# A change to a kernel

A Trainium2 kernel in raw Bass. Each change is traced through the code before it is run; then its result is given, and at the end why.

## The inputs

From the reference program:

~~~python
kernel_name = 'mk_conv_attn_hybrid_d2_conv_nchw384_r4_d7ed9b'
~~~

The reference program's inputs, by name, type and shape:

~~~text
x: float32 [16, 96, 16, 16]
L0_conv_w_i2s: float32 [192, 96, 1, 3]
L0_conv_w_s2s: float32 [192, 48, 1, 3]
L0_conv_w_skip: float32 [96, 48, 1, 1]
L0_conv_b_skip: float32 [96]
L1_attn_Wq: float32 [6, 96, 16]
L1_attn_Wk: float32 [6, 96, 16]
L1_attn_Wv: float32 [6, 96, 16]
L1_attn_Wp: float32 [96, 96]
L1_attn_bp: float32 [96]
L1_ffn_gate_w: float32 [96, 4]
L1_ffn_gate_b: float32 [4]
L1_ffn_w1: float32 [4, 96, 384]
L1_ffn_b1: float32 [4, 384]
L1_ffn_w2: float32 [4, 384, 96]
L1_ffn_b2: float32 [4, 96]
~~~

## The kernel

This version passes the check below. Parts that the changes do not touch are left out, as marked.

~~~python
from contextlib import ExitStack
import concourse.bass as bass
from concourse import mybir
F32 = mybir.dt.float32
F32R = mybir.dt.float32r
BF16 = mybir.dt.bfloat16
ALU = mybir.AluOpType
ACT = mybir.ActivationFunctionType
AX = mybir.AxisListType
B, C, ROWS, W = 16, 96, 16, 16
FEAT = 48
PADW = W + 1
HPADW = W + 2
GATE_M = 64 + FEAT
HALF = B // 2
HC = HALF * W
HEADS, HS = 6, 16
VW = 32
VB = 3 * VW + HS
TT = 128
SPB = 4
BT = SPB * TT
NBLK = B * ROWS * W // BT
STEPS = 2 * ROWS
E, HID = 4, 384
NCH = E * HID // 128
CPE = HID // 128
SCALE = float(C) ** -0.5
GATE_STEPS = 14
HG = (3, 2)
UNITS = [(a, t, h) for a in range(2) for t in range(2) for h in range(0, HEADS, HG[t])]
NU = len(UNITS)
TILE_END = [1 + max(u for u, (a, t, _) in enumerate(UNITS) if 2 * a + t == s) for s in range(SPB)]
FILL = [16, 3, 3, 2, 3, 3, 2, 2, 2, 0]
TAIL = SPB * NCH - sum(FILL)
TAIL_EARLY = min(TAIL, 9)
PT_ON_ACT = (1, 2, 4, 6, 8, 9)
EARLY_T0, EARLY_XT = 1, 4
def hybrid_kernel(nc, x, w_input, w_state, b_skip, wq, wk, wv, wp, bp,
                  gate_w, gate_b, w1, b1, w2, b2, ident, ident_bf, causal_bf, lower, out):
    with ExitStack() as ctx:
        def sb(name, shape, dt=F32):
            return ctx.enter_context(nc.sbuf_tensor(name, shape, dt))
        def bank(name):
            return ctx.enter_context(nc.psum_tensor(name, [128, 512], F32))
        def sem(name):
            return ctx.enter_context(nc.semaphore(name))
# ... lines 48 to 61 left out
        whi = sb("whi", [C, 2 * C + 128], F32R)
        wlo = sb("wlo", [C, 2 * C + 128], F32R)
# ... lines 64 to 97 left out
        x1hi = sb("x1hi", [C, BT], F32R)
        x1lo = sb("x1lo", [C, BT], F32R)
        x1f = sb("x1f", [C, BT])
        q_cur = sb("q_cur", [C, 2, BT], F32R)
        q_st = sb("q_st", [C, 2, BT], F32R)
        k_cur = sb("k_cur", [C, 2, BT], F32R)
        k_bd = sb("k_bd", [C, 2, 2, 2, 3, 2 * TT], F32R)
# ... lines 105 to 139 left out
        M = bank("M")
        A = bank("A")
        S = [bank("S0"), bank("S1")]
        T = bank("T")
        F = [bank("F0"), bank("F1"), bank("F2")]
        G = F + [A]
        L1 = [F[0], A, F[1], F[2]]
        L2 = [F[0], F[2], F[1], F[2]]
        K = [M, T]
        def last_chunk(bank):
            return max(c for c in range(NCH) if L1[c % 4] is bank)
# ... lines 151 to 154 left out
        q_ready = sem("q_ready")
        k_ready = sem("k_ready")
# ... lines 157 to 168 left out
        t0_done = sem("t0_done")
        x1hi_done = sem("x1hi_done")
        qhi_done = sem("qhi_done")
        khi_done = sem("khi_done")
        v_done = sem("v_done")
        exp_done = sem("exp_done")
# ... lines 175 to 183 left out
        ln1_aggr = sem("ln1_aggr")
        xh_done = sem("xh_done")
        x1lo_done = sem("x1lo_done")
        qlo_done = sem("qlo_done")
        klo_done = sem("klo_done")
        max_done = sem("max_done")
        rden_done = sem("rden_done")
# ... lines 191 to 193 left out
        ln2_aggr = sem("ln2_aggr")
        xh2_done = sem("xh2_done")
        x2lo_done = sem("x2lo_done")
        route_dve = sem("route_dve")
        comb = sem("comb")
        scaled = sem("scaled")
        rs1_step = sem("rs1_step")
        rs2_step = sem("rs2_step")
        tb_done = sem("tb_done")
        x1f_done = sem("x1f_done")
        t1p_done = sem("t1p_done")
        w_input_in = sem("w_input_in")
        w_rec_in = sem("w_rec_in")
        x_in = [sem(f"x_in{i}") for i in range(4)]
        w_in = sem("w_in")
        w1_in = sem("w1_in")
        t_staged = sem("t_staged")
        q_in = [sem("q_in0"), sem("q_in1")]
        q_in_first = [sem("q_in_first0"), sem("q_in_first1")]
        kbd_in = [[sem(f"kbd_in{a}{g}") for g in range(2)] for a in range(2)]
        y_out = sem("y_out")
        zeroed = sem("zeroed")
        w_dve = sem("w_dve")
        w_act = sem("w_act")
        W_REC, W_QK, W_ALL = 4, 5, 10
        N_WIN = 14
        block = ctx.enter_context(nc.Block())
        def x_row(r0):
            return x_pad[:, bass.ds(r0 * (B * PADW), B * PADW)].rearrange("p (b w) -> p b w", w=PADW)
        KBD = 6 * 16
        TRI = 3 * HS
        def out_parts(slot):
            return [divmod(i, NCH) for i in range(sum(FILL[:slot]), sum(FILL[:slot + 1]))]
        def wait_alone(eng, semaphore, value):
            if not isinstance(value, int):
                value = eng.snap(eng.to_reg(value))
            eng.wait_ge(zeroed, 5)
            eng.wait_ge(semaphore, value)
        def as_f32(ap):
            return ap.bitcast(F32)
        def queries_taken(eng, n, g):
            if isinstance(n, int) and n == 0:
                eng.wait_ge(q_in_first[g], 32)
            else:
                eng.wait_ge(q_in[g], 32 * n)
        def load_queries(eng, g, taken):
            for part in range(2):
                eng.dma_start(as_f32(q_st[part * TRI:(part + 1) * TRI, g, :]),
                              as_f32(q_cur[g * TRI:(g + 1) * TRI, part, :])).then_inc(taken[g], 16)
        @block.sync
        def _(sp):
            row = B * PADW
            sp.dma_start(win_sb[:], w_input).then_inc(w_input_in, 16)
            for i, (r0, r1) in enumerate(((0, 2), (2, 4), (4, 10), (10, ROWS))):
                sp.dma_start(x_pad[:, r0 * row:r1 * row], x[:, r0 * row:r1 * row]).then_inc(x_in[i], 16)
                if i == 0:
                    sp.dma_start(wst_sb[:], w_state).then_inc(w_rec_in, 16)
                if i == 1:
                    sp.dma_start(bsk_sb[:], b_skip).then_inc(w_rec_in, 16)
                if i == 3:
                    for dst, src in ((id_sb[:], ident), (idb_sb[:], ident_bf), (causal_sb[:], causal_bf),
                                     (lower_sb[:], lower), (wraw[:, 0:C], wq), (wraw[:, C:2 * C], wk),
                                     (wraw[:, 2 * C:], gate_w), (wv_sb[:], wv), (wp_sb[:], wp), (bp_sb[:], bp),
                                     (gb_sb[:], gate_b), (b1_sb[:], b1), (b2_sb[:], b2), (w2_sb[:], w2)):
                        sp.dma_start(dst, src).then_inc(w_in, 16)
                    sp.dma_start(w1raw, w1).then_inc(w1_in, 16)
            def stage(n):
                sp.dma_start(t_st[:], t_cm[:, bass.ds(n * BT, BT)]).then_inc(t_staged, 16)
            def load_keys(a, g):
                cols = slice(a * 2 * TT, (a + 1) * 2 * TT)
                for i in range(3):
                    h = 3 * g + i
                    rows_h = slice(h * HS, (h + 1) * HS)
                    upper, lower_ = slice(i * HS, (i + 1) * HS), slice(TRI + i * HS, TRI + (i + 1) * HS)
                    sp.dma_start(as_f32(k_bd[upper, a, :, g, i, :]), as_f32(k_cur[rows_h, :, cols])
                                 ).then_inc(kbd_in[a][g], 16)
                    sp.dma_start(as_f32(k_bd[lower_, a, 0, g, i, :]), as_f32(k_cur[rows_h, 0, cols])
                                 ).then_inc(kbd_in[a][g], 16)
            def store_y(n):
                wait_alone(sp, comb, 16 * n + 16)
                sp.dma_start(out[bass.ds(n, 1)].rearrange("a p s c -> p (a s) c"), y_sb[:]).then_inc(y_out, 16)
            def body(n, first=False, store=True, more=True):
                if first:
                    sp.wait_ge(klo_done, 1)
                    load_keys(0, 0)
                    load_keys(0, 1)
                else:
                    wait_alone(sp, scores_ready, NU * n)
                    wait_alone(sp, qlo_done, n + 1)
                    load_queries(sp, 0, q_in)
                    load_queries(sp, 1, q_in)
                    wait_alone(sp, klo_done, n + 1)
                    load_keys(0, 0)
                    load_keys(0, 1)
                if store:
                    store_y(n - 2)
                load_keys(1, 0)
                load_keys(1, 1)
                if more:
                    wait_alone(sp, tt_ready, n + 2)
                    stage(n + 2)
            sp.wait_ge(zeroed, 5)
            sp.wait_ge(t_half, STEPS)
            stage(1)
            body(0, first=True, store=False)
            body(1, store=False)
            with sp.Fori(2, NBLK - 2) as n:
                body(n)
            for n in range(NBLK - 2, NBLK):
                body(n, more=False)
            store_y(NBLK - 2)
            for s0, s1 in ((0, SPB - 1), (SPB - 1, SPB)):
                sp.wait_ge(comb, 16 * (NBLK - 1) + 4 * s1)
                sp.dma_start(out[NBLK - 1, :, s0:s1], y_sb[:, s0:s1]).then_inc(y_out, 16)
            sp.wait_ge(y_out, 16 * (NBLK + 1))
        @block.gpsimd
        def _(pool):
            nc.gpsimd.memset(h_pad[:], 0.0).then_inc(zeroed, 1)
            nc.gpsimd.memset(c2[:], 0.0).then_inc(zeroed, 1)
            nc.gpsimd.memset(as_f32(k_bd[:]), 0.0).then_inc(zeroed, 1)
            nc.gpsimd.memset(v_cur[:], 0.0).then_inc(zeroed, 1)
            nc.gpsimd.memset(nhalf[:], -0.5).then_inc(zeroed, 1)
            pool.wait_ge(zeroed, 5)
            def rstd1(n):
                wait_alone(pool, ln1_aggr, 4 * n + 4)
                nc.gpsimd.tensor_scalar(ve1[:], mv1[:, :, 1], 1e-5, None, ALU.add).then_inc(rs1_step, 1)
                pool.wait_ge(rs1_step, 2 * n + 1)
                nc.gpsimd.tensor_tensor(rs1[:], ve1[:], nhalf[:], ALU.pow).then_inc(rs1_step, 1)
            def rstd2(n, s):
                wait_alone(pool, ln2_aggr, 4 * n + s + 1)
                nc.gpsimd.tensor_scalar(ve2[:, s:s + 1], mv2[:, s, 1:2], 1e-5, None, ALU.add).then_inc(rs2_step, 1)
                pool.wait_ge(rs2_step, 8 * n + 2 * s + 1)
                nc.gpsimd.tensor_tensor(rs2[:, s:s + 1], ve2[:, s:s + 1], nhalf[:, 0:1], ALU.pow).then_inc(rs2_step, 1)
            def residual(n):
                pool.wait_ge(t0_done, n + 1)
                nc.gpsimd.tensor_tensor(tb[:], t0[:], bp_sb[:].unsqueeze(1).to_broadcast((128, SPB, C)),
                                        ALU.add).then_inc(tb_done, 1)
            def scale(n, u):
                wait_alone(pool, rden_done, NU * n + u + 1)
                _, t, _ = UNITS[u]
                nk = TT * (t + 1)
                for i in range(HG[t]):
                    p = p_sb[:, u % 3, i * nk:(i + 1) * nk]
                    last = nc.gpsimd.tensor_scalar(p, p, rden[:, u % 3, i:i + 1], 1.0, ALU.mult, ALU.mult)
                last.then_inc(scaled, 1)
            def x1_whole(n):
                wait_alone(pool, x1lo_done, n + 1)
                nc.gpsimd.tensor_tensor(x1f[:], as_f32(x1hi[:]), as_f32(x1lo[:]), ALU.add).then_inc(x1f_done, 1)
            def keep_t1(n, first):
                wait_alone(pool, t1_done, 4 * n + 4)
                if not first:
                    wait_alone(pool, comb, 16 * n)
                nc.gpsimd.tensor_copy(t1p[:], t1[:]).then_inc(t1p_done, 1)
            def body(n, first=False, last=False):
                scale(n, 0)
                for j in range(NU):
                    if j + 1 < NU:
                        scale(n, j + 1)
                    if j == EARLY_T0 + 1 and not last:
                        rstd1(n + 1)
                    for s in range(SPB - 1):
                        if j == TILE_END[s] + 1:
                            rstd2(n, s)
                rstd2(n, SPB - 1)
                keep_t1(n, first)
                if not last:
                    residual(n + 1)
                    x1_whole(n + 1)
            pool.wait_ge(w_in, 16 * N_WIN)
            rstd1(0)
            residual(0)
            x1_whole(0)
            pool.wait_ge(qlo_done, 1)
            load_queries(nc.gpsimd, 0, q_in_first)
            load_queries(nc.gpsimd, 1, q_in_first)
            body(0, first=True)
            with pool.Fori(1, NBLK - 1) as n:
                body(n)
            body(NBLK - 1, last=True)
        def take_pt(eng, n, u, first=False):
            t = UNITS[u][1]
            w = HG[t] * (t + 1) * TT
            eng.wait_ge(pt_ready, NU * n + u + 1)
            if u >= 2 or not first:
                eng.wait_ge(av_ready, NU * n + u - 1)
            copy = nc.scalar.copy if u in PT_ON_ACT else nc.vector.tensor_copy
            copy(pt_sb[:, u % 2, 0:w], T[:, 0:w]).then_inc(pt_done, 1)
        @block.scalar
        def _(act):
            def cell_gates(m, hb, src):
                act.wait_ge(gates_ready, m + 1)
                v = src[:, 0:2 * HC].rearrange("p (c n) -> p c n", c=2)
                nc.scalar.activation(t_fg[:, hb], v[64:64 + FEAT], ACT.Tanh, scale=0.5).then_inc(gates_tanh, 1)
                nc.scalar.activation(t_ig[:, hb], v[0:FEAT], ACT.Tanh, scale=0.5).then_inc(gates_tanh, 1)
            def cell_out(m, hb):
                act.wait_ge(cell_dve, 5 * m + 4)
                nc.scalar.activation(tc_sb[:, hb], c4[:, hb], ACT.Tanh, scale=0.25).then_inc(cell_tanh, 1)
            def rec0(it):
                for q in range(4):
                    m = 4 * it + q
                    cell_gates(m, q % 2, G[q])
                    cell_out(m, q % 2)
            rec0(0)
            with act.Fori(1, ROWS // 2) as it:
                rec0(it)
            act.wait_ge(w_in, 16 * N_WIN)
            nc.scalar.copy(whi[:], wraw[:]).then_inc(w_act, 1)
            def take_t0(n, first=False):
                act.wait_ge(tt_ready, n + 1)
                if not first:
                    act.wait_ge(tb_done, n)
                nc.scalar.copy(t0[:], M[:, 0:SPB * C].rearrange("p (s c) -> p s c", s=SPB)).then_inc(t0_done, 1)
            def take_x1(n):
                act.wait_ge(xt_ready, n + 1)
                nc.scalar.copy(x1hi[:], M[0:C, :]).then_inc(x1hi_done, 1)
            def take_q(n):
                act.wait_ge(q_ready, n + 1)
                nc.scalar.mul(q_cur[:, 0, :], S[0][0:C, :], SCALE).then_inc(qhi_done, 1)
            def take_k(n):
                act.wait_ge(k_ready, n + 1)
                nc.scalar.copy(k_cur[:, 0, :], S[1][0:C, :]).then_inc(khi_done, 1)
            def take_v(n):
                act.wait_ge(v_ready, n + 1)
                nc.scalar.copy(v_cur[:, :, :, 0:3 * VW].rearrange("p s b (u w) -> p s b u w", w=VW)[..., 0:HS],
                               M[:, 0:SPB * C].rearrange("p (s b u d) -> p s b u d", s=SPB, b=2, u=3)
                               ).then_inc(v_done, 1)
            def exps(n, u, first=False):
                act.wait_ge(max_done, NU * n + u + 1)
                if u >= 3 or not first:
                    act.wait_ge(pt_ready, NU * n + u - 2)
                _, t, _ = UNITS[u]
                nk = TT * (t + 1)
                for i in range(HG[t]):
                    last = nc.scalar.activation(p_sb[:, u % 3, i * nk:(i + 1) * nk], S[u % 2][:, i * nk:(i + 1) * nk],
                                                ACT.Exp, bias=nmax[:, u % 3, i:i + 1],
                                                accum_out=den[:, u % 3, i:i + 1])
                last.then_inc(exp_done, 1)
            def heads_out(n, s, first=False):
                act.wait_ge(av_ready, NU * n + TILE_END[s])
                if s or not first:
                    act.wait_ge(proj_ready, 4 * n + s)
                nc.scalar.copy(o_t[:], A[0:C, 0:TT]).then_inc(ot_done, 1)
            def body(n, first=False, last=False):
                if not first:
                    act.wait_ge(route_dve, GATE_STEPS * (n - 1) + 3)
                    nc.scalar.activation(ge[:], gd[:], ACT.Exp).then_inc(route_exp, 1)
                exps(n, 0, first)
                take_v(n)
                exps(n, 1, first)
                for j in range(NU):
                    for s in range(SPB - 1):
                        if j == TILE_END[s]:
                            heads_out(n, s, first)
                    if j in PT_ON_ACT:
                        take_pt(act, n, j, first)
                    if j + 2 < NU:
                        exps(n, j + 2, first)
                    if j == EARLY_T0 and not last:
                        take_t0(n + 1)
                    if j == EARLY_XT and not last:
                        take_x1(n + 1)
                heads_out(n, SPB - 1, first)
                if not last:
                    for per_sample in kbd_in:
                        for taken in per_sample:
                            act.wait_ge(taken, KBD * (n + 1))
                    for g in range(2):
                        queries_taken(act, n, g)
                    take_q(n + 1)
                    take_k(n + 1)
                act.wait_ge(x2t_ready, n + 1)
                nc.scalar.copy(x2hi[:], T[0:C, :]).then_inc(x2hi_done, 1)
                if not first:
                    act.wait_ge(y_ready, 4 * n)
                for c in range(NCH):
                    act.wait_ge(hid_ready, NCH * n + c + 1)
                    nc.scalar.activation(hid[:, c, :], L1[c % 4][:], ACT.Gelu, bias=b1_sb[:, c:c + 1]
                                         ).then_inc(gelu_done, 1)
                    if c == 3:
                        act.wait_ge(route_ready, n + 1)
                        nc.scalar.copy(gt_sb[:], M[0:E, :]).then_inc(route_copied, 1)
            take_t0(0, first=True)
            take_x1(0)
            take_k(0)
            take_q(0)
            nc.scalar.copy(b2t[:], b2_sb[:]).then_inc(w_act, 1)
            act.wait_ge(w1_in, 16)
            nc.scalar.copy(w1hi[:], w1raw).then_inc(w_act, 1)
            body(0, first=True)
            with act.Fori(1, NBLK - 1) as n:
                body(n)
            body(NBLK - 1, last=True)
            act.wait_ge(route_dve, GATE_STEPS * (NBLK - 1) + 3)
            nc.scalar.activation(ge[:], gd[:], ACT.Exp).then_inc(route_exp, 1)
        @block.vector
        def _(dve):
            V = nc.vector
            steps = [0]
            def setup_step(ins):
                steps[0] += 1
                ins.then_inc(w_dve, 1)
            dve.wait_ge(w_input_in, 16)
            setup_step(V.tensor_tensor(wi_sb[:, 1], wi_sb[:, 1], wim_sb[:], ALU.mult))
            dve.wait_ge(w_rec_in, 16 * 2)
            setup_step(V.tensor_scalar(wsa_sb[:], wsa_sb[:], 0.5, None, ALU.mult))
            setup_step(V.tensor_scalar(wsb_sb[:], wsb_sb[:], 0.5, None, ALU.mult))
            setup_step(V.scalar_tensor_tensor(wsk_sb[:], wsk_sb[:], 0.5, wskm_sb[:], ALU.mult, ALU.mult))
            dve.wait_ge(zeroed, 2)
            def split_qk_weights():
                dve.wait_ge(w_act, 1)
                setup_step(V.tensor_tensor(wlo[:], wraw[:], as_f32(whi[:]), ALU.subtract))
            def split_expert_weights():
                setup_step(V.memset(as_f32(ones2[:]), 1.0))
                dve.wait_ge(w_act, 2)
                setup_step(V.tensor_tensor(b2l[:], b2_sb[:], as_f32(b2t[:]), ALU.subtract))
                setup_step(V.tensor_scalar(b2p[:], as_f32(b2t[:]), id_sb[0:2, 0:1], None, ALU.mult))
                dve.wait_ge(w_act, 3)
                setup_step(V.tensor_tensor(w1lo[:], w1raw, as_f32(w1hi[:]), ALU.subtract))
                dve.wait_ge(w_dve, W_ALL - 1)
                setup_step(V.scalar_tensor_tensor(b2hl[:], b2l[:], id_sb[0:2, 1:2], b2p[:], ALU.mult, ALU.add))
                assert steps[0] == W_ALL
            def cell(m, hb):
                dve.wait_ge(gates_tanh, 2 * m + 1)
                V.tensor_scalar(g1[:, hb], t_fg[:, hb, 1], 1.0, None, ALU.add).then_inc(cell_dve, 1)
                V.scalar_tensor_tensor(fc[:, hb], t_fg[:, hb, 0], 1.0, c2[:, hb], ALU.add, ALU.mult).then_inc(cell_dve, 1)
                dve.wait_ge(gates_tanh, 2 * m + 2)
                dve.wait_ge(cell_dve, 5 * m + 1)
                V.scalar_tensor_tensor(ig[:, hb], t_ig[:, hb, 1], 1.0, g1[:, hb], ALU.add, ALU.mult).then_inc(cell_dve, 1)
                dve.wait_ge(cell_dve, 5 * m + 3)
                V.tensor_tensor(c4[:, hb], fc[:, hb], ig[:, hb], ALU.add).then_inc(cell_dve, 1)
                dve.wait_ge(cell_dve, 5 * m + 4)
                V.tensor_scalar(c2[:, hb], c4[:, hb], 0.5, None, ALU.mult).then_inc(cell_dve, 1)
            def cell_h(m, hb, first=False):
                dve.wait_ge(cell_tanh, m + 1)
                if not first:
                    dve.wait_ge(skip_ready, m - 1)
                o = t_ig[:, hb, 0].rearrange("p (b w) -> p b w", w=W)
                t = tc_sb[:, hb].rearrange("p (b w) -> p b w", w=W)
                bs = slice(hb * HALF, (hb + 1) * HALF)
                V.scalar_tensor_tensor(h_pad[0:FEAT, bs, 1:1 + W], o, 1.0, t, ALU.add, ALU.mult).then_inc(h_ready, 1)
                V.scalar_tensor_tensor(h_pad[64:64 + FEAT, bs, 0:W], o, 1.0, t, ALU.add, ALU.mult).then_inc(h_ready, 1)
            def add_skip(m, hb, row):
                dve.wait_ge(skip_ready, m + 1)
                bs = slice(hb * HALF, (hb + 1) * HALF)
                dst = t_cm[:].rearrange("p (b t) -> p b t", t=ROWS * W)[:, bs, bass.ds(row * W, W)]
                V.scalar_tensor_tensor(dst, K[hb][0:C, 0:HC].rearrange("p (b w) -> p b w", w=W),
                                       bsk_sb[:, 0:1], x_row(row)[:, bs, 1:], ALU.add, ALU.add).then_inc(t_half, 1)
            def rec0(it, first):
                for q in range(4):
                    m, hb = 4 * it + q, q % 2
                    cell(m, hb)
                    cell_h(m, hb, first=first and q < 2)
                    if q >= 2 or not first:
                        add_skip(m - 2, hb, 2 * it + q // 2 - 1)
# ... lines 548 to 556 left out
            def norm1(n):
                dve.wait_ge(t0_done, n + 1)
                for s in range(SPB):
                    V.bn_stats(st1[:, s], t0[:, s]).then_inc(ln1_stats, 1)
                wait_alone(dve, ln1_stats, 4 * n + 4)
                for s in range(SPB):
                    V.bn_aggr(mv1[:, s], st1[:, s]).then_inc(ln1_aggr, 1)
            def normalize1(n):
                dve.wait_ge(rs1_step, 2 * n + 2)
                for s in range(SPB):
                    V.tensor_scalar(xh[:, s], t0[:, s], mv1[:, s, 0:1], rs1[:, s:s + 1],
                                    ALU.subtract, ALU.mult).then_inc(xh_done, 1)
            def x1_rest(n):
                dve.wait_ge(x1hi_done, n + 1)
                V.tensor_tensor(x1lo[:], M[0:C, :], as_f32(x1hi[:]), ALU.subtract).then_inc(x1lo_done, 1)
            def q_rest(n):
                dve.wait_ge(qhi_done, n + 1)
                V.scalar_tensor_tensor(q_cur[:, 1, :], S[0][0:C, :], SCALE, as_f32(q_cur[:, 0, :]), ALU.mult, ALU.subtract
                                       ).then_inc(qlo_done, 1)
            def k_rest(n):
                dve.wait_ge(khi_done, n + 1)
                V.tensor_tensor(k_cur[:, 1, :], S[1][0:C, :], as_f32(k_cur[:, 0, :]), ALU.subtract
                                ).then_inc(klo_done, 1)
            def row_max(n, u):
                _, t, _ = UNITS[u]
                nk = TT * (t + 1)
                dve.wait_ge(scores_ready, NU * n + u + 1)
                V.tensor_reduce(nmax[:, u % 3, 0:HG[t]], S[u % 2][:, 0:HG[t] * nk].rearrange("p (h k) -> p h k", k=nk),
                                AX.X, ALU.max, negate=True).then_inc(max_done, 1)
            def recip(n, u):
                dve.wait_ge(exp_done, NU * n + u + 1)
                hg = HG[UNITS[u][1]]
                V.reciprocal(rden[:, u % 3, 0:hg], den[:, u % 3, 0:hg]).then_inc(rden_done, 1)
            def attn_residual(n, s, first=False):
                dve.wait_ge(proj_ready, 4 * n + s + 1)
                dve.wait_ge(tb_done, n + 1)
                if s == 0 and not first:
                    dve.wait_ge(t1p_done, n)
                V.tensor_tensor(t1[:, s], M[:, 0:C], tb[:, s], ALU.add).then_inc(t1_done, 1)
                dve.wait_ge(t1_done, 4 * n + s + 1)
                V.bn_stats(st2[:, s], t1[:, s]).then_inc(ln2_stats, 1)
                wait_alone(dve, ln2_stats, 4 * n + s + 1)
                V.bn_aggr(mv2[:, s], st2[:, s]).then_inc(ln2_aggr, 1)
            def normalize2(n, s):
                dve.wait_ge(rs2_step, 8 * n + 2 * s + 2)
                V.tensor_scalar(xh2[:, s], t1[:, s], mv2[:, s, 0:1], rs2[:, s:s + 1],
                                ALU.subtract, ALU.mult).then_inc(xh2_done, 1)
            def route(n, part):
                base = GATE_STEPS * n
                ej = (128, SPB, E, E)
# ... lines 607 to 643 left out
            def combine(n, s, first):
                dve.wait_ge(y_ready, 4 * n + s + 1)
                dve.wait_ge(t1p_done, n + 1)
                if s == 0 and not first:
                    dve.wait_ge(y_out, 16 * n)
                for e in range(E):
                    if e:
                        dve.wait_ge(comb, 16 * n + 4 * s + e)
                    V.scalar_tensor_tensor(y_sb[:, s], L2[s][:, e * C:(e + 1) * C], gw[:, s, e:e + 1],
                                           t1p[:, s] if e == 0 else y_sb[:, s], ALU.mult, ALU.add).then_inc(comb, 1)
            def body(n, first=False, second=False, last=False):
                if not first:
                    route(n - 1, 1)
                recip(n, 0)
                if first:
                    row_max(0, 1)
                else:
                    route(n - 1, 2)
                for j in range(NU):
                    if j + 2 < NU:
                        row_max(n, j + 2)
                    if j + 1 < NU:
                        recip(n, j + 1)
                    if j not in PT_ON_ACT:
                        take_pt(dve, n, j, first)
                    if j == EARLY_XT + 1 and not last:
                        x1_rest(n + 1)
                    if not first and j:
                        for s, c in out_parts(j - 1):
                            if c == NCH - 1:
                                combine(n - 1, s, second)
                    if not last:
                        if j == EARLY_T0 + 1:
                            norm1(n + 1)
                        if j == EARLY_T0 + 2:
                            normalize1(n + 1)
                    for s in range(SPB - 1):
                        if j == TILE_END[s] + 1:
                            attn_residual(n, s, first)
                        if j == TILE_END[s] + 2:
                            normalize2(n, s)
                attn_residual(n, SPB - 1)
                if not last:
                    q_rest(n + 1)
                normalize2(n, SPB - 1)
                if not last:
                    k_rest(n + 1)
                dve.wait_ge(x2hi_done, n + 1)
                V.tensor_tensor(x2lo[:], T[0:C, :], as_f32(x2hi[:]), ALU.subtract).then_inc(x2lo_done, 1)
                if not first:
                    for s in range(sum(FILL[:-1]) // NCH, SPB):
                        combine(n - 1, s, second)
                route(n, 0)
                if not last:
                    row_max(n + 1, 0)
                    row_max(n + 1, 1)
# ... lines 700 to 716 left out
        def _(pe):
            mm = nc.tensor.matmul
            def split3(dst, hi_l, lo_l, hi_r, lo_r, stop=True, **kw):
                mm(dst, hi_l, hi_r, start=True, stop=False, **kw)
                mm(dst, hi_l, lo_r, start=False, stop=False, **kw)
                return mm(dst, lo_l, hi_r, start=False, stop=stop, **kw)
            def input_part(m, q, row, ready=False, fresh=False):
                bs = slice(q % 2 * HALF, (q % 2 + 1) * HALF)
                if not fresh:
                    pe.wait_ge(gates_tanh, 2 * m - 6)
                xr = x_row(row)
                for c in range(2):
                    for tap in range(2):
                        last = mm(G[q][0:GATE_M, c * HC:(c + 1) * HC], wi_sb[:, tap, c], xr[:, bs, tap:tap + W],
                                  start=(c == 0 and tap == 0), stop=ready, skip_group_check=True)
                if ready:
                    last.then_inc(gates_ready, 1)
            def state_part(m, q):
                bs = slice(q % 2 * HALF, (q % 2 + 1) * HALF)
                pe.wait_ge(h_ready, 2 * m - 2)
                for c in range(2):
                    d = G[q][0:GATE_M, c * HC:(c + 1) * HC]
                    mm(d, wsa_sb[:, c], h_pad[:, bs, 0:W], start=False, stop=False, skip_group_check=True)
                    last = mm(d, wsb_sb[:, c], h_pad[:, bs, 2:2 + W], start=False, stop=True, skip_group_check=True)
                last.then_inc(gates_ready, 1)
            def skip(m, hb, fresh=False):
                bs = slice(hb * HALF, (hb + 1) * HALF)
                if not fresh:
                    pe.wait_ge(t_half, m - 1)
                mm(K[hb][0:C, 0:HC], wsk_sb[:], h_pad[:, bs, 1:1 + W], start=True, stop=True).then_inc(skip_ready, 1)
            def half_step(m, q, row, fresh=False, more=True):
                state_part(m, q)
                skip(m - 2, q % 2, fresh)
                if more:
                    input_part(m + 2, (q + 2) % 4, row + 1)
            pe.wait_ge(w_dve, 1)
            pe.wait_ge(x_in[0], 16)
            for m in range(4):
                input_part(m, m, m // 2, ready=m < 2, fresh=True)
            pe.wait_ge(w_dve, W_REC)
            pe.wait_ge(zeroed, 2)
# ... lines 758 to 764 left out
                    half_step(4 * it + q, q, 2 * it + q // 2)
            for m in range(STEPS - 4, STEPS):
                half_step(m, m % 4, m // 2, more=m < STEPS - 2)
            def keep_clock(count):
                for _ in range(count):
                    mm(F[0][:, 0:HG[0] * TT], idb_sb[:], causal_sb[:], start=True, stop=True)
            pe.wait_ge(w_in, 16 * N_WIN)
            pe.wait_ge(gates_tanh, 2 * STEPS - 6)
            for hb in range(2):
                keep_clock((6, 8)[hb])
                pe.wait_ge(h_ready, 2 * STEPS - 2 + 2 * hb)
                skip(STEPS - 2 + hb, hb)
            keep_clock(2)
            def tokens_first(n):
                src = t_cm if isinstance(n, int) and n == 0 else t_st
                if src is t_st:
                    pe.wait_ge(t_staged, 16 * n)
                for s in range(SPB):
                    last = nc.tensor.transpose(M[:, s * C:(s + 1) * C], src[:, s * TT:(s + 1) * TT], id_sb[0:C, 0:C])
                last.then_inc(tt_ready, 1)
            def channels_first(n):
                pe.wait_ge(xh_done, 4 * n + 4)
                for s in range(SPB):
                    last = nc.tensor.transpose(M[0:C, s * TT:(s + 1) * TT], xh[:, s], id_sb[:])
                last.then_inc(xt_ready, 1)
            def project_q(n):
                pe.wait_ge(x1lo_done, n + 1)
                split3(S[0][0:C, :], whi[:, 0:C], wlo[:, 0:C], x1hi[:], x1lo[:]).then_inc(q_ready, 1)
            def project_k(n):
                split3(S[1][0:C, :], whi[:, C:2 * C], wlo[:, C:2 * C], x1hi[:], x1lo[:]).then_inc(k_ready, 1)
            def project_v(n):
                pe.wait_ge(x1f_done, n + 1)
                for s in range(SPB):
                    last = mm(M[:, s * C:(s + 1) * C], x1f[:, s * TT:(s + 1) * TT], wv_sb[:], start=True, stop=True)
                last.then_inc(v_ready, 1)
            def scores(n, u):
                a, t, h0 = UNITS[u]
                nh, nk, s = HG[t], TT * (t + 1), 2 * a + t
                if u >= 2:
                    pe.wait_ge(exp_done, NU * n + u - 1)
                elif u == 0:
                    pe.wait_ge(qlo_done, n + 1)
                    pe.wait_ge(klo_done, n + 1)
                if u < 2:
                    queries_taken(pe, n, u)
                if t == 0:
                    pe.wait_ge(kbd_in[a][h0 // 3], KBD * (n + 1))
                dst = S[u % 2][:, 0:nh * nk].rearrange("p (h k) -> p h k", k=nk)
                ts = slice(s * TT, (s + 1) * TT)
                for g in range(h0 // 3, (h0 + nh - 1) // 3 + 1):
                    i0, i1 = max(h0 - 3 * g, 0), min(h0 + nh - 3 * g, 3)
                    d = dst[:, 3 * g + i0 - h0:3 * g + i1 - h0]
                    mm(d, q_st[:, g, ts], k_bd[:, a, 0, g, i0:i1, 0:nk], start=(3 * g + i0 == h0), stop=False,
                       skip_group_check=True)
                    mm(d, q_st[:, g, ts], k_bd[:, a, 1, g, i0:i1, 0:nk], start=False, stop=False,
                       skip_group_check=True)
                mm(dst[:, :, nk - TT:nk], idb_sb[:], causal_sb[:, 0:nh, :], start=False, stop=True, skip_group_check=True
                   ).then_inc(scores_ready, 1)
            def probs_t(n, u, first=False):
                pe.wait_ge(scaled, NU * n + u + 1)
                if u:
                    pe.wait_ge(pt_done, NU * n + u)
                elif not first:
                    pe.wait_ge(x2lo_done, n)
                t = UNITS[u][1]
                for i in range(HG[t] * (t + 1)):
                    last = nc.tensor.transpose(T[:, i * TT:(i + 1) * TT], p_sb[:, u % 3, i * TT:(i + 1) * TT], id_sb[:])
                last.then_inc(pt_ready, 1)
            def values(n, u, first=False):
                a, t, h0 = UNITS[u]
                s = 2 * a + t
                pe.wait_ge(pt_done, NU * n + u + 1)
                if u == 0:
                    pe.wait_ge(v_done, n + 1)
                if h0 == 0:
                    if s or not first:
                        pe.wait_ge(ot_done, 4 * n + s)
                    if s == 0 and not first:
                        pe.wait_ge(gelu_done, NCH * (n - 1) + last_chunk(A) + 1)
                for kt in range(t + 1):
                    for i in range(HG[t]):
                        h = h0 + i
                        c0 = (i * (t + 1) + kt) * TT
                        v = v_cur[:, 2 * a + kt].rearrange("p b w -> p (b w)")[:, h * VW:(h + 1) * VW]
                        last = mm(A[VW * (h % 3):VW * (h % 3) + VW, 0:TT], v, pt_sb[:, u % 2, c0:c0 + TT],
                                  start=(kt == 0 and h < 3), stop=(kt == t and h >= 3), skip_group_check=True)
                last.then_inc(av_ready, 1)
            def project_out(n, s):
                pe.wait_ge(ot_done, 4 * n + s + 1)
                mm(M[:, 0:C], o_t[:], wp_sb[:], start=True, stop=True).then_inc(proj_ready, 1)
            def expert_out(n, parts):
                for s, c in parts:
                    dst = L2[s]
                    if c == 0:
                        if s == 3:
                            pe.wait_ge(comb, 16 * n + 8)
                        else:
                            pe.wait_ge(gelu_done, NCH * n + last_chunk(dst) + 1)
                        mm(dst[:, 0:E * C], ones2[:], b2hl[:], start=True, stop=False, skip_group_check=True)
                    if s == 0:
# ... lines 865 to 870 left out
            def expert_hidden(n, chunks, first):
                for c in chunks:
# ... lines 873 to 882 left out
                    if c == 0:
                        pe.wait_ge(x2lo_done, n + 1)
                    mm(dst, w1hi[:, cs], x2lo[:], start=False, stop=True).then_inc(hid_ready, 1)
            def body(n, first=False, last=False):
                tail = [divmod(i, NCH) for i in range(SPB * NCH - TAIL, SPB * NCH)]
                for j in range(NU):
# ... lines 889 to 906 left out
                    for s in range(SPB - 1):
                        if j == TILE_END[s] + 1:
# ... lines 909 to 913 left out
                            elif s == 0:
                                pe.wait_ge(t0_done, n + 2)
                            elif s == 1:
                                pe.wait_ge(x1lo_done, n + 2)
                            else:
                                pe.wait_ge(t1_done, 4 * n + s)
                            project_out(n, s)
                if not last:
                    pe.wait_ge(exp_done, NU * n + NU)
                    project_q(n + 1)
                values(n, NU - 1, first)
                if not last:
                    project_k(n + 1)
                pe.wait_ge(t1_done, 4 * n + 3)
                project_out(n, SPB - 1)
                if not first:
                    expert_out(n - 1, tail[0:TAIL_EARLY])
                if first:
                    keep_clock(16)
                pe.wait_ge(xh2_done, 4 * n + 4)
                pe.wait_ge(pt_done, NU * n + NU)
                for s in range(SPB):
                    ins = nc.tensor.transpose(T[0:C, s * TT:(s + 1) * TT], xh2[:, s], id_sb[:])
                ins.then_inc(x2t_ready, 1)
                if not first:
# ... lines 939 to 942 left out
                expert_hidden(n, range(0, 3), first)
                pe.wait_ge(t1_done, 4 * n + 4)
                split3(M[:], whi[:, 2 * C:], wlo[:, 2 * C:], x2hi[:], x2lo[:]).then_inc(route_ready, 1)
                expert_hidden(n, range(3, 6), first)
                wait_alone(pe, route_copied, n + 1)
                for s in range(SPB):
                    ins = nc.tensor.transpose(M[:, s * E:(s + 1) * E], gt_sb[:, s * TT:(s + 1) * TT], id_sb[0:E, 0:E])
                ins.then_inc(route_t_ready, 1)
                expert_hidden(n, range(6, 9), first)
                if not last:
                    scores(n + 1, 0)
                expert_hidden(n, range(9, NCH), first)
                if not last:
                    pe.wait_ge(route_dve, GATE_STEPS * n + 1)
                    project_v(n + 1)
                    scores(n + 1, 1)
            pe.wait_ge(t_half, STEPS)
            tokens_first(0)
            keep_clock(20)
            pe.wait_ge(t0_done, 1)
            channels_first(0)
            keep_clock(5)
            pe.wait_ge(w_dve, W_QK)
            pe.wait_ge(x1lo_done, 1)
            project_k(0)
            project_q(0)
            project_v(0)
            keep_clock(24)
            scores(0, 0)
            keep_clock(6)
            scores(0, 1)
            body(0, first=True)
            with pe.Fori(1, NBLK - 1) as n:
                body(n)
            body(NBLK - 1, last=True)
            for s in range(SPB):
                expert_out(NBLK - 1, [(s, c) for c in range(NCH)])
def kernel(x, L0_conv_w_i2s, L0_conv_w_s2s, L0_conv_w_skip, L0_conv_b_skip, L1_attn_Wq, L1_attn_Wk, L1_attn_Wv,
           L1_attn_Wp, L1_attn_bp, L1_ffn_gate_w, L1_ffn_gate_b, L1_ffn_w1, L1_ffn_b1, L1_ffn_w2, L1_ffn_b2):
    import ml_dtypes
    import numpy as np
    import concourse.bacc as bacc
    from concourse.bass_utils import run_bass_kernel_spmd
    f = np.float32
    bf = ml_dtypes.bfloat16
    GROUP = 3
    a = {}
    xp = np.zeros((C, ROWS, B, PADW), f)
    xp[:, :, :, 1:] = np.asarray(x).transpose(1, 2, 0, 3)
    a["x"] = xp.reshape(C, -1)
    per = FEAT // GROUP
# ... lines 994 to 999 left out
    group = np.arange(C) * GROUP // C
    seen = (np.repeat(np.arange(GROUP), per)[None, :] >= group[:, None]).astype(f)
    wi_mask = np.zeros((C, 2, GATE_M), f)
    for g in range(4):
# ... lines 1004 to 1011 left out
    wk_skip[0:FEAT] = np.asarray(L0_conv_w_skip)[:, :, 0, 0].T
    skip_mask[0:FEAT] = group[None, :] >= (np.arange(FEAT) * GROUP // FEAT)[:, None]
    a["w_state"] = np.concatenate([ws_a.reshape(GATE_M, -1), ws_b.reshape(GATE_M, -1), wk_skip, skip_mask], axis=1)
    a["b_skip"] = np.asarray(L0_conv_b_skip).reshape(C, 1)
    a["wq"], a["wk"], a["wv"] = (np.asarray(z).transpose(1, 0, 2).reshape(C, C)
                                 for z in (L1_attn_Wq, L1_attn_Wk, L1_attn_Wv))
    a["wp"] = np.asarray(L1_attn_Wp).reshape(2, 3, HS, C).transpose(1, 0, 2, 3).reshape(C, C)
    a["bp"] = np.broadcast_to(np.asarray(L1_attn_bp), (128, C))
    gw = np.zeros((C, 128), f)
    gw[:, 0:E] = np.asarray(L1_ffn_gate_w)
    a["gate_w"] = gw
    a["gate_b"] = np.broadcast_to(np.tile(np.asarray(L1_ffn_gate_b), SPB), (128, SPB * E))
# ... lines 1024 to 1036 left out
    for name, v in a.items():
        v = np.ascontiguousarray(v)
        arrays[f"in_{name}"] = v
        args[name] = nc.dram_tensor(f"in_{name}", v.shape, mybir.dt.from_np(v.dtype), kind="ExternalInput").ap()
    args["out"] = nc.dram_tensor("out_y", (NBLK, 128, SPB, C), F32, kind="ExternalOutput").ap()
# ... lines 1042 to 1046 left out
~~~

## The check

Each version is built for the chip and then run in the instruction-level simulator with its race detector on. The run must end, and the outputs must be finite and agree with the reference within bounds. A version can fail by a data race, a semaphore race, a deadlock, NaN or inf, wrong values, a read of memory that it has not written, or a refusal by the build. The simulator fills memory that was never written with NaN and refuses most reads of bytes that still belong to an earlier tile. The race detector takes semaphore waits and drains, with what follows from them, as order. Queue order serves between TensorE's matmuls and transposes, except in the row-tile case below; on another engine it does not order a compute instruction's write after an earlier compute instruction's read, whatever the distance. It also counts as data races, when nothing orders them, two engines on one PSUM bank and 32-partition quadrant, reads included; two matmuls from different row tiles of one tiling mode into one bank and quadrant; and two Pool instructions in which different Q7 cores both read or both write the same 16 partitions, the cores being counted from each operand's start partition. A wait on an engine's compute instruction covers its earlier compute instructions. Most reads of SBUF or PSUM bytes last written under another tensor's name are refused, padding included.

## Change 1, to the kernel above

~~~diff
--- before.py
+++ after.py
@@ -212,6 +212,7 @@
         q_in_first = [sem("q_in_first0"), sem("q_in_first1")]
         kbd_in = [[sem(f"kbd_in{a}{g}") for g in range(2)] for a in range(2)]
         y_out = sem("y_out")
+        kbd_in_first = sem("kbd_in_first")
         zeroed = sem("zeroed")
         w_dve = sem("w_dve")
         w_act = sem("w_act")
@@ -236,10 +237,32 @@
                 eng.wait_ge(q_in_first[g], 32)
             else:
                 eng.wait_ge(q_in[g], 32 * n)
-        def load_queries(eng, g, taken):
-            for part in range(2):
+        def keys_taken(eng, n, a, g):
+            if (a, g) != (0, 1):
+                eng.wait_ge(kbd_in[a][g], KBD * (n + 1))
+            elif isinstance(n, int) and n == 0:
+                eng.wait_ge(kbd_in_first, KBD)
+            else:
+                eng.wait_ge(kbd_in[a][g], KBD * n)
+        def load_queries(eng, g, taken, parts=(0, 1)):
+            for part in parts:
                 eng.dma_start(as_f32(q_st[part * TRI:(part + 1) * TRI, g, :]),
                               as_f32(q_cur[g * TRI:(g + 1) * TRI, part, :])).then_inc(taken[g], 16)
+        def load_keys(eng, a, g, n=None):
+            taken = kbd_in_first if n is not None and (a, g) == (0, 1) else kbd_in[a][g]
+            cols = slice(a * 2 * TT, (a + 1) * 2 * TT)
+            if n is not None:
+                wait_alone(eng, khi_done, n + 1)
+            for below in ((True, False) if n is not None else (False, True)):
+                if n is not None and not below:
+                    wait_alone(eng, klo_done, n + 1)
+                for i in range(3):
+                    rows_h = slice((3 * g + i) * HS, (3 * g + i + 1) * HS)
+                    if below:
+                        dst, src = k_bd[TRI + i * HS:TRI + (i + 1) * HS, a, 0, g, i, :], k_cur[rows_h, 0, cols]
+                    else:
+                        dst, src = k_bd[i * HS:(i + 1) * HS, a, :, g, i, :], k_cur[rows_h, :, cols]
+                    eng.dma_start(as_f32(dst), as_f32(src)).then_inc(taken, 16)
         @block.sync
         def _(sp):
             row = B * PADW
@@ -259,36 +282,24 @@
                     sp.dma_start(w1raw, w1).then_inc(w1_in, 16)
             def stage(n):
                 sp.dma_start(t_st[:], t_cm[:, bass.ds(n * BT, BT)]).then_inc(t_staged, 16)
-            def load_keys(a, g):
-                cols = slice(a * 2 * TT, (a + 1) * 2 * TT)
-                for i in range(3):
-                    h = 3 * g + i
-                    rows_h = slice(h * HS, (h + 1) * HS)
-                    upper, lower_ = slice(i * HS, (i + 1) * HS), slice(TRI + i * HS, TRI + (i + 1) * HS)
-                    sp.dma_start(as_f32(k_bd[upper, a, :, g, i, :]), as_f32(k_cur[rows_h, :, cols])
-                                 ).then_inc(kbd_in[a][g], 16)
-                    sp.dma_start(as_f32(k_bd[lower_, a, 0, g, i, :]), as_f32(k_cur[rows_h, 0, cols])
-                                 ).then_inc(kbd_in[a][g], 16)
             def store_y(n):
                 wait_alone(sp, comb, 16 * n + 16)
                 sp.dma_start(out[bass.ds(n, 1)].rearrange("a p s c -> p (a s) c"), y_sb[:]).then_inc(y_out, 16)
             def body(n, first=False, store=True, more=True):
                 if first:
-                    sp.wait_ge(klo_done, 1)
-                    load_keys(0, 0)
-                    load_keys(0, 1)
+                    load_keys(sp, 0, 0, n)
                 else:
                     wait_alone(sp, scores_ready, NU * n)
                     wait_alone(sp, qlo_done, n + 1)
                     load_queries(sp, 0, q_in)
                     load_queries(sp, 1, q_in)
                     wait_alone(sp, klo_done, n + 1)
-                    load_keys(0, 0)
-                    load_keys(0, 1)
+                    load_keys(sp, 0, 0)
+                    load_keys(sp, 0, 1)
                 if store:
                     store_y(n - 2)
-                load_keys(1, 0)
-                load_keys(1, 1)
+                load_keys(sp, 1, 0)
+                load_keys(sp, 1, 1)
                 if more:
                     wait_alone(sp, tt_ready, n + 2)
                     stage(n + 2)
@@ -361,11 +372,9 @@
                     x1_whole(n + 1)
             pool.wait_ge(w_in, 16 * N_WIN)
             rstd1(0)
+            x1_whole(0)
+            load_keys(nc.gpsimd, 0, 1, 0)
             residual(0)
-            x1_whole(0)
-            pool.wait_ge(qlo_done, 1)
-            load_queries(nc.gpsimd, 0, q_in_first)
-            load_queries(nc.gpsimd, 1, q_in_first)
             body(0, first=True)
             with pool.Fori(1, NBLK - 1) as n:
                 body(n)
@@ -454,9 +463,9 @@
                         take_x1(n + 1)
                 heads_out(n, SPB - 1, first)
                 if not last:
-                    for per_sample in kbd_in:
-                        for taken in per_sample:
-                            act.wait_ge(taken, KBD * (n + 1))
+                    for a in range(2):
+                        for g in range(2):
+                            keys_taken(act, n, a, g)
                     for g in range(2):
                         queries_taken(act, n, g)
                     take_q(n + 1)
@@ -476,6 +485,12 @@
             take_x1(0)
             take_k(0)
             take_q(0)
+            act.wait_ge(qhi_done, 1)
+            for g in range(2):
+                load_queries(act, g, q_in_first, parts=(0,))
+            act.wait_ge(qlo_done, 1)
+            for g in range(2):
+                load_queries(act, g, q_in_first, parts=(1,))
             nc.scalar.copy(b2t[:], b2_sb[:]).then_inc(w_act, 1)
             act.wait_ge(w1_in, 16)
             nc.scalar.copy(w1hi[:], w1raw).then_inc(w_act, 1)
@@ -783,8 +798,8 @@
                     last = nc.tensor.transpose(M[:, s * C:(s + 1) * C], src[:, s * TT:(s + 1) * TT], id_sb[0:C, 0:C])
                 last.then_inc(tt_ready, 1)
             def channels_first(n):
-                pe.wait_ge(xh_done, 4 * n + 4)
                 for s in range(SPB):
+                    pe.wait_ge(xh_done, 4 * n + s + 1)
                     last = nc.tensor.transpose(M[0:C, s * TT:(s + 1) * TT], xh[:, s], id_sb[:])
                 last.then_inc(xt_ready, 1)
             def project_q(n):
@@ -808,7 +823,7 @@
                 if u < 2:
                     queries_taken(pe, n, u)
                 if t == 0:
-                    pe.wait_ge(kbd_in[a][h0 // 3], KBD * (n + 1))
+                    keys_taken(pe, n, a, h0 // 3)
                 dst = S[u % 2][:, 0:nh * nk].rearrange("p (h k) -> p h k", k=nk)
                 ts = slice(s * TT, (s + 1) * TT)
                 for g in range(h0 // 3, (h0 + nh - 1) // 3 + 1):
@@ -961,15 +976,19 @@
             keep_clock(20)
             pe.wait_ge(t0_done, 1)
             channels_first(0)
-            keep_clock(5)
+            keep_clock(3)
             pe.wait_ge(w_dve, W_QK)
+            pe.wait_ge(x1hi_done, 1)
+            for dst, cols in ((S[1], slice(C, 2 * C)), (S[0], slice(0, C))):
+                mm(dst[0:C, :], whi[:, cols], x1hi[:], start=True, stop=False)
+                mm(dst[0:C, :], wlo[:, cols], x1hi[:], start=False, stop=False)
             pe.wait_ge(x1lo_done, 1)
-            project_k(0)
-            project_q(0)
+            for dst, cols, ready in ((S[1], slice(C, 2 * C), k_ready), (S[0], slice(0, C), q_ready)):
+                mm(dst[0:C, :], whi[:, cols], x1lo[:], start=False, stop=True).then_inc(ready, 1)
             project_v(0)
-            keep_clock(24)
+            keep_clock(16)
             scores(0, 0)
-            keep_clock(6)
+            keep_clock(3)
             scores(0, 1)
             body(0, first=True)
             with pe.Fori(1, NBLK - 1) as n:
~~~

### Trace

1. The diff, hunk by hunk.
- New semaphore `kbd_in_first`.
- New `keys_taken`; `load_queries` gains `parts`; `load_keys` becomes shared, with optional `n` (writes `k_bd`, reads `k_cur`, waits `khi_done`/`klo_done`).
- SP: local `load_keys` removed; block 0 loads only (0,0), then (1,0) and (1,1).
- Pool preamble: `x1_whole(0)`, keys (0,1), then `residual(0)`; query loads gone.
- ACT `body`: `keys_taken` replaces the `kbd_in` waits.
- ACT preamble: four query DMAs, `q_cur` to `q_st`.
- PE `channels_first`: one `xh_done` wait per transpose, bank M.
- PE `scores`: `keys_taken`.
- PE preamble: the projections into S[0], S[1] are split around `x1lo_done`; `keep_clock` counts shrink.

2. Key semaphore counts. KBD = 96, and each `load_keys` issues 3 + 3 DMAs of 16, so 96. Block 0: kbd_in[0][0], [1][0] and [1][1] reach 96 from SP; `kbd_in_first` reaches 96 from Pool. Block 1 adds 96 to all four, so kbd_in[0][1] is 96 there and 96n after block n. `keys_taken` asks 96(n+1) for the three others, 96 of `kbd_in_first` at integer 0, and 96n of kbd_in[0][1] afterwards. NBLK = 8: the last block asks 672 of [0][1] and 768 of the others, and SP supplies exactly those. PE reaches block 1 through `scores(n + 1, ...)` with integer n+1 = 1, asking 96. Inside Fori the value is not an int and takes the last branch, where n ≥ 1. The counts agree.

3. Can a later block's increment meet one of these waits? SP `body(n+1)` waits `qlo_done` n+2. DVE `q_rest(n+1)` gives that after `qhi_done`, which ACT posts after its `keys_taken(act, n, ...)`. SP also waits `scores_ready` NU*(n+1) with NU = 10, after all PE waits of block n. No increment of block n+1 precedes a wait of block n. Each semaphore has one issuing queue and is waited at its full total.

4. Bytes of the keys. Below: `k_bd[48+16i : 64+16i, a, 0, g, i, :]` from `k_cur[rows_h, 0, cols]`, [16,256] each. Otherwise: `k_bd[16i : 16i+16, a, :, g, i, :]` from `k_cur[rows_h, :, cols]`, [16,2,256]. These are the old ranges, and the six are disjoint. The lower DMAs read only part 0 after `khi_done`, while `k_rest` may write part 1: different bytes. The upper ones follow `klo_done`. The zero fill precedes both: SP through `wait_alone` on zeroed ≥ 5, Pool through its own wait. Both views are fp32, so nothing casts.

5. Overwrites after the Pool keys. `take_k(1)` writes `k_cur` part 0 after ACT waits `kbd_in_first` 96; `k_rest(1)` writes part 1 after `khi_done` 2. SP's block 1 DMA into `k_bd` (0,1) waits `scores_ready` 10, and `scores(0, 1)` had waited `kbd_in_first`. Units 2 to 4 also read (0,·), and their scores lie within the 10. Both directions are ordered.

6. Queries. ACT waits `qhi_done` 1, a completion signal of its own copy, then issues part 0 for g = 0, 1 and, after `qlo_done` 1, part 1. Each q_in_first[g] gets 2 × 16 = 32, the waited value. The destination rows 0:48 and 48:96 are disjoint. `take_q(1)` follows `queries_taken(act, 0, g)`; SP's block 1 writes to `q_st` follow `scores_ready` 10. ACT is a legal HWDGE issuer. Nothing remains open on the data side.

7. Does the ACT wait for `qlo_done` close a cycle? ACT posts w_act 2 and 3 only after it now, and DVE `split_expert_weights` waits for both. If DVE called that before `q_rest(0)`, the two would hang. The DVE preamble is left out, so its place is unseen. What is printed: `q_rest` itself needs only `qhi_done`, and the expert weights are used after block 0's attention. In the old code w_act 2 already came after `take_q(0)`, so such an order would have held up the first scores. No cycle is shown; this stays the residual uncertainty.

8. The Pool preamble. `load_keys` waits khi and klo, which need PE projections from `x1lo`, ACT copies and DVE `k_rest`. The printed part of that chain has no `tb_done`. `residual(0)` comes later: `take_t0(1)` waits `tb_done` 1 and `attn_residual` waits `tb_done` n+1, both explicit and both later. `project_v(0)` needs `x1f_done`, now posted before the key DMAs. `x1f_done` no longer covers `residual(0)`, but the readers of `tb` and the writer of `t0` name `tb_done` themselves. Losing Pool's `qlo_done` wait leaves later Pool work alone: `scale` waits `rden_done`.

9. `channels_first`. Transpose s reads `xh[:, s]` and waits 4n+s+1: 1, 2, 3, 4 at n = 0; 13 to 16 at n = 3. DVE posts those in the order of s. Could the old wait for the fourth have protected M? `normalize1` emits its four instructions back to back and none touches PSUM, so the fourth adds no order concerning M beyond the first. The first already follows `t0_done` through `norm1`. Any `t1_done` guard in the omitted PE body is untouched by the diff. DVE writing `xh[:, s+1]` touches other bytes. Bank M holds only PE writes until `xt_ready`, posted on the last transpose.

10. Split projections. S[1]: start with whi·x1hi, add wlo·x1hi; the same for S[0]; then whi·x1lo with stop on each. By the Trainium skill's PSUM page a first matmul clears only its own bank and quadrants, so a start in S[0] cannot wipe S[1]'s partial sum. The three products are those of `split3`. Operands are F32R, [96,96] against [96,512], one bank. `wlo` is covered by w_dve 5, `x1hi` by `x1hi_done` 1, `x1lo` by its own wait. ACT reads S[1] after `k_ready` while PE writes S[0], a different bank. `scores(0, 0)` waits both `qlo_done` and `klo_done` before reusing either.

11. `keep_clock` writes F[0] with fewer repeats and nothing reads those values; no ordering hangs on its count. One more semaphore and no new buffer: space does not grow.

12. No fault is found. The riskiest new access is Pool's (0,1) key load against the next `k_cur` and `k_bd` writes, closed by `eng.wait_ge(kbd_in_first, KBD)` on ACT and PE. The remaining doubt is a hang through the unseen DVE preamble order. The forecast is a pass.

Verdict before the run: it passes the check (chance of passing: 88 in 100).

### Result

The version passed the check. It also gave the right result on a Trainium2 chip.

## Why change 1 passed

A near version failed with a data race:

~~~text
RaceCondition: Single-core race (core 0)
READ(q_cur) without proper synchronization with prior op WRITE(q_cur) which is Activation instruction #101, but this READ is only synchronized with Activation instructions through #99. The current op is SDMA packets on HWDGE queue of Activation (qActDynamicHW) engines 0,1,2,3,4,5,6,7,8,9,10,11,12,13,14,15 (#0 on engine 0).
Prior Instruction I-737 : ACT Activation wait:S[q_ready]>=1 out=[dt.float32r@q_cur_set:[[1024, 96], [1, 512]]] in=[dt.float32@S0_set:[[512, 96], [1, 512]], 0, 0.10206207261596575, 0] func=ActivationFunctionType.Identity  update:S[qhi_done]++1
[cut]
~~~

From that version to this one (the hunks that bear on the fault; 6 others are left out):

~~~diff
--- before.py
+++ after.py
@@ -477,4 +486,5 @@
             take_k(0)
             take_q(0)
+            act.wait_ge(qhi_done, 1)
             for g in range(2):
                 load_queries(act, g, q_in_first, parts=(0,))
~~~

The easiest place to break is the ACT preamble. `take_q(0)` writes part 0 of `q_cur` with `nc.scalar.mul(...)`, and `load_queries(act, g, q_in_first, parts=(0,))` then reads it by DMA from the same engine's queue. Standing later on the queue does not make the data landed. The skill's PSUM page says the sequencer waits only for prior instructions to be dispatched, and that a semaphore update attached to the instruction fires on completion.

`act.wait_ge(qhi_done, 1)` supplies that wait. The near version lacks it. Its message names the write as Activation instruction #101 (I-737, `update:S[qhi_done]++1`) and the read as SDMA packets on `qActDynamicHW`, synchronized only through #99. The semaphore, output and queue match exactly these lines. The rule comes from the message and the check's statement that waits and drains make order.

Part 1 is ordered by `act.wait_ge(qlo_done, 1)`, after DVE's `q_rest(0)`.

Change 1 also gives Pool's first key load its own `kbd_in_first`. Without it, Pool and SP would both increment `kbd_in[0][1]`, in blocks 0 and 1. Whether that alone would be refused was not run. Now Pool's 96 is waited for on its own, and SP's total is waited for at `KBD * n`.

The trace in hindsight. The forecast was right. Step 6 decided it: it names `qhi_done` 1 as the completion signal ahead of the part 0 DMAs, which is the line the near version lacks. Steps 2 and 3 recount correctly: 6 DMAs of 16 give 96, and in the last of 8 blocks the totals are 672 and 768.



Step 12 ranks the Pool key load as the riskiest access, while the recorded failure was at the query load that step 6 had closed. Step 7 rested on the left-out DVE preamble, and its doubt about a hang is settled for this version by the run that ended. The remark in step 9 on `t1_done` guards concerned partly left-out lines of `body`.

To carry over. When a DMA is moved onto the queue of the engine that computes its source, check for a wait that covers the completion of that very write, or an explicit drain, before the DMA is issued; place on the queue is not enough.
